# Two-layer causal transformer with layer norm and SiLU feed-forward, split float32r

A Trainium2 kernel in raw Bass, and a series of changes to it. Each change is traced through the code, then its result is given.

The kernel runs two layers over each of two batches, with `x` held in SBUF through both layers of a batch. Operands of the projections and the feed-forward are split into float32r high and low parts and each of those products is the sum of three matmuls; the scores stack the same three terms in one contraction, and the values are weighed in float32. Weights stream through two staging buffers that gpsimd splits into five ring slots. Two PSUM ring buffers carry transposes, projections, scores and gate/up tiles in the order of `ring_order`, with `ring_full` raised by the tensor engine and `ring_drained` by the vector engine; four more banks hold transposed scores, weighted values with their denominators, and output rows. Counting semaphores, most with targets that depend on `it`, order the engines and DMAs.

## The inputs

The reference program's inputs, by name, type and shape:

~~~text
L0_attn_a_x: float32 [2, 1024, 512]
L0_attn_a_W_qkv: float32 [1536, 512]
L0_attn_a_b_qkv: float32 [1536]
L0_attn_a_W_out: float32 [512, 512]
L0_attn_a_b_out: float32 [512]
L0_attn_b_w_qkv: float32 [512, 1536]
L0_attn_b_b_qkv: float32 [1536]
L0_attn_b_w_proj: float32 [512, 512]
L0_attn_b_b_proj: float32 [512]
L0_ffn_w_gate: float32 [2048, 512]
L0_ffn_w_up: float32 [2048, 512]
L0_ffn_w_down: float32 [512, 2048]
~~~

## The kernel

This version passes the check below.

~~~python
from contextlib import ExitStack
import concourse.bass as bass
from concourse import mybir
F32 = mybir.dt.float32
F32R = mybir.dt.float32r
BF16 = mybir.dt.bfloat16
ALU = mybir.AluOpType
ACT = mybir.ActivationFunctionType
P = 128
BATCH, TOKENS, DIM, HIDDEN, HEADS = 2, 1024, 512, 2048, 16
LAYERS = 2
HEAD = DIM // HEADS
SCALE = float(HEAD) ** -0.5
EPS = 1e-5
KT = DIM // P
TT = TOKENS // P
CHUNK = 512
CT = CHUNK // P
CHUNKS = TOKENS // CHUNK
GH = P // HEAD
GROUPS = HEADS // GH
UNITS = GROUPS * CHUNKS
BLOCK = 256
BT = BLOCK // P
BLOCKS = HIDDEN // BLOCK
STEPS = BLOCKS * CHUNKS
SLOT = 1024
V_SLOTS, QK_SLOT0, WO_SLOT0, FFN_SLOT0 = (0, 1), 2, 2 + GROUPS, 4 + GROUPS
SLOTS = FFN_SLOT0 + 3 * BLOCKS
RING_SLOTS = 5
SHIFT_AT, SHIFT = WO_SLOT0, (-SLOTS) % RING_SLOTS
def place(i):
    return (i + (SHIFT if i >= SHIFT_AT else 0)) % RING_SLOTS
def slot_before(i):
    return max((j for j in range(i) if place(j) == place(i)), default=None)
def unit(u):
    return u // CHUNKS, u % CHUNKS
def key_tiles(u):
    return CT * (unit(u)[1] + 1)
def ring_order():
    yield from (("ln1", 0), ("ln1", 1), ("v", 0), ("v", 1), ("proj", 0))
    yield from (("ln1", 2), ("ln1", 3), ("v", 2), ("v", 3))
    for u in range(UNITS):
        if u:
            yield ("proj", u)
        yield from (("s1", u, s) for s in range(GH * CT))
        yield ("mt", u)
    yield from (("ln2", 0), ("ln2", 1))
    for x in range(STEPS):
        yield from (("gu", x, t) for t in range(BT))
        if x == 0:
            yield from (("ln2", 2), ("ln2", 3))
RING = {name: n for n, name in enumerate(ring_order())}
RING_USES = len(RING)
assert RING_USES % 2 == 0 and SLOTS % 2 == 0
J_BASE = [sum(key_tiles(v) for v in range(u)) for u in range(UNITS)]
KEY_STEPS = sum(key_tiles(u) for u in range(UNITS))
S2_STEPS = GH * KEY_STEPS
ROWS = TT + STEPS * CT
HID_TILES = STEPS * BT
QK_DMAS = 2 * 3 * GH
def block_kernel(nc, x_in, attn_w, ffn_w, qk_bias, row_bias, out):
    with ExitStack() as ctx:
        def sb(name, shape, dt=F32):
            return ctx.enter_context(nc.sbuf_tensor(name, shape, dt))
        def sem(name):
            return ctx.enter_context(nc.semaphore(name))
        x = sb("x", [P, TT, DIM])
        xt_hi = sb("xt_hi", [P, KT, TOKENS], F32R)
        xt_lo = sb("xt_lo", [P, KT, TOKENS], F32R)
        v = sb("v", [P, TT, DIM])
        attn = sb("attn", [P, GROUPS, TOKENS])
        k_stack = sb("k_stack", [P, 3, GH, CHUNK], F32R)
        q_stack = sb("q_stack", [P, 2, GH, CHUNK], F32R)
        h_parts = q_stack[:, :, :, :].rearrange("p b (s t) n -> p b s t n", s=2)
        prob = sb("prob", [P, 2, GH, CHUNK])
        silu = prob[:, 0, 0:2, :]
        hidden = prob[:, 1, 0:2, :]
        qk_hi = sb("qk_hi", [P, 2, CHUNK], F32R)
        qk_lo = sb("qk_lo", [P, 2, CHUNK], F32R)
        mask_row = sb("mask_row", [P, TOKENS], BF16)
        xn = sb("xn", [P, 2, DIM])
        sum_out = xn[:, :, :].bitcast(BF16)
        w_hi = sb("w_hi", [P, RING_SLOTS, SLOT], F32R)
        w_lo = sb("w_lo", [P, RING_SLOTS, SLOT], F32R)
        w_stage = sb("w_stage", [P, 2, SLOT])
        recip = sb("recip", [P, CHUNK])
        bias_rows = sb("bias_rows", [P, 2, DIM])
        bias_qk = sb("bias_qk", [P, 2, GROUPS])
        ident = sb("ident", [P, P])
        ones = sb("ones", [P, HEAD])
        row_max = sb("row_max", [P, 2, GH * CT])
        nm_hi = sb("nm_hi", [GH * CT, P], F32R)
        nm_lo = sb("nm_lo", [GH * CT, P], F32R)
        stats = sb("stats", [P, TT, 6])
        mean_var = sb("mean_var", [P, TT, 2])
        var_eps = sb("var_eps", [P, TT])
        rstd = sb("rstd", [P, TT])
        minus_half = sb("minus_half", [P, CT])
        ring = [ctx.enter_context(nc.psum_tensor(f"ring{i}", [P, 2, CHUNK], F32)) for i in range(2)]
        bank = [ctx.enter_context(nc.psum_tensor(f"bank{i}", [P, CHUNK], F32)) for i in range(4)]
        out_bank, den_bank = bank[2], bank[3]
        x_loaded, x_stored, bias_loaded = sem("x_loaded"), sem("x_stored"), sem("bias_loaded")
        w_loaded = [sem("w_loaded0"), sem("w_loaded1")]
        qk_stacked = [sem("qk_stacked0"), sem("qk_stacked1")]
        max_stacked = [sem("max_stacked0"), sem("max_stacked1")]
        const_ready, w_split, w_hi_done = sem("const_ready"), sem("w_split"), sem("w_hi_done")
        rstd_ready, out_bias_added, mask_done = sem("rstd_ready"), sem("out_bias_added"), sem("mask_done")
        ring_full, s2_full, pv_done, rows_full = sem("ring_full"), sem("s2_full"), sem("pv_done"), sem("rows_full")
        xt_hi_ready, qk_hi_ready, prob_ready, silu_ready = (
            sem("xt_hi_ready"), sem("qk_hi_ready"), sem("prob_ready"), sem("silu_ready"))
        ring_drained, stats_done, var_ready, xn_ready = (
            sem("ring_drained"), sem("stats_done"), sem("var_ready"), sem("xn_ready"))
        max_ready, nm_hi_done, max_split, recip_done = (
            sem("max_ready"), sem("nm_hi_done"), sem("max_split"), sem("recip_done"))
        attn_ready, attn_hi_done, attn_split = sem("attn_ready"), sem("attn_hi_done"), sem("attn_split")
        h_hi_done, h_ready, rows_drained = sem("h_hi_done"), sem("h_ready"), sem("rows_drained")
        RING_CREDIT = 2
        def buffer_of(name):
            return ring[RING[name] % 2]
        def full(it, name):
            return it * RING_USES + RING[name] + 1
        def drained(it, name):
            return it * RING_USES + RING[name] + 1 + RING_CREDIT
        def buffer_free(it, name):
            return it * RING_USES + RING[name] - 1 + RING_CREDIT
        def stacked(it, u, each):
            return 16 * each * (it * (UNITS // 2) + u // 2 + 1)
        CONSTS = 5
        def wait_alone(eng, semaphore, value):
            if not isinstance(value, int):
                value = eng.snap(eng.to_reg(value))
            eng.wait_ge(const_ready, CONSTS)
            eng.wait_ge(semaphore, value)
        block = ctx.enter_context(nc.Block())
        @block.sync
        def _(sp):
            def load_weights(i, it, attn_src):
                if i >= 2 or it is not None:
                    wait_alone(sp, w_split, (0 if it is None else it * SLOTS) + i - 1)
                j = i % SLOTS
                src = attn_src[j] if j < FFN_SLOT0 else ffn_w[j - FFN_SLOT0]
                sp.dma_start(w_stage[:, j % 2, :], src).then_inc(w_loaded[j % 2], 16)
            def load_biases(layer):
                sp.dma_start(bias_qk[:, :, :], qk_bias[layer]).then_inc(bias_loaded, 16)
                for r in range(2):
                    sp.dma_start(bias_rows[:, r, :], row_bias[layer, r:r + 1, :].to_broadcast([P, DIM])
                                 ).then_inc(bias_loaded, 16)
            def stack_qk(it, u):
                wait_alone(sp, ring_drained, drained(it, ("proj", u)))
                done = qk_stacked[u % 2]
                for h in range(GH):
                    rows = slice(h * HEAD, (h + 1) * HEAD)
                    q, k = q_stack[:, u % 2, h, :], k_stack[:, u % 3, h, :]
                    for n, (qs, ks) in enumerate(((qk_hi, qk_hi), (qk_lo, qk_hi), (qk_hi, qk_lo))):
                        to = slice(n * HEAD, (n + 1) * HEAD)
                        sp.dma_start(q[to].bitcast(F32), qs[rows, 0, :].bitcast(F32)).then_inc(done, 16)
                        sp.dma_start(k[to].bitcast(F32), ks[rows, 1, :].bitcast(F32)).then_inc(done, 16)
            def stack_max(it, u):
                wait_alone(sp, max_split, it * UNITS + u + 1)
                for r, part in ((3 * HEAD, nm_hi), (3 * HEAD + 1, nm_lo)):
                    row = q_stack[r:r + 1, u % 2, :, :].rearrange("p h (t n) -> p (h t) n", n=P)
                    sp.dma_start(row.bitcast(F32), part[:, :].bitcast(F32)).then_inc(max_stacked[u % 2], 16)
            load_biases(0)
            for i in range(4):
                load_weights(i, None, attn_w[0])
            with sp.Fori(0, BATCH) as b:
                xb, ob = (t[b].rearrange("(t p) d -> p t d", p=P) for t in (x_in, out))
                for c in range(CHUNKS):
                    sp.dma_start(x[:, c * CT:(c + 1) * CT, :], xb[:, c * CT:(c + 1) * CT, :]).then_inc(x_loaded, 16)
                with sp.Fori(0, LAYERS) as layer:
                    it = b * LAYERS + layer
                    own, other = attn_w[layer], attn_w[1 - layer]
                    load_weights(4, it, own)
                    stack_qk(it, 0)
                    load_weights(5, it, own)
                    load_weights(6, it, own)
                    stack_max(it, 0)
                    load_weights(7, it, own)
                    for u in range(1, UNITS):
                        stack_qk(it, u)
                        stack_max(it, u)
                        if u == UNITS - 2:
                            load_weights(8, it, own)
                    for i in range(9, 12):
                        load_weights(i, it, own)
                    wait_alone(sp, out_bias_added, it * TT + TT)
                    load_biases(1 - layer)
                    for i in range(12, SLOTS + 4):
                        load_weights(i, it, own if i < SLOTS else other)
                wait_alone(sp, rows_drained, (b * LAYERS + LAYERS) * ROWS)
                for c in range(CHUNKS):
                    sp.dma_start(ob[:, c * CT:(c + 1) * CT, :], x[:, c * CT:(c + 1) * CT, :]).then_inc(x_stored, 16)
                wait_alone(sp, x_stored, b * 16 * CHUNKS + 16 * CHUNKS)
            for s in w_loaded:
                sp.wait_ge(s, 16 * (BATCH * LAYERS * SLOTS + 4) // 2)
            sp.wait_ge(bias_loaded, 48 * (BATCH * LAYERS + 1))
        @block.gpsimd
        def _(pool):
            def split_weights(it, i):
                j = i % SLOTS
                n = it * SLOTS + i
                wait_alone(pool, w_loaded[j % 2], (it * (SLOTS // 2) + i // 2 + 1) * 16)
                before = slot_before(j)
                if before is None and i >= SLOTS:
                    before = max(q for q in range(SLOTS) if place(q) == place(j))
                if before is not None:
                    after = last_product(before)
                    if after[0] == "rows":
                        wait_alone(pool, rows_full, it * ROWS + after[1] + 1)
                    else:
                        wait_alone(pool, ring_full, full(it, after))
                hi, lo, src = w_hi[:, place(j), :], w_lo[:, place(j), :], w_stage[:, j % 2, :]
                pool.tensor_scalar(hi, src, 1.0, 0.0, ALU.mult, ALU.add).then_inc(w_hi_done, 1)
                pool.wait_ge(w_hi_done, n + 1)
                pool.tensor_tensor(lo, src, hi.bitcast(F32), ALU.subtract).then_inc(w_split, 1)
            def last_product(i):
                if i in V_SLOTS:
                    return ("v", TT // 2 - 1)
                if i < WO_SLOT0:
                    return ("proj", (i - QK_SLOT0) * CHUNKS + CHUNKS - 1)
                if i < FFN_SLOT0:
                    return ("rows", TT - 1)
                b, part = divmod(i - FFN_SLOT0, 3)
                x_last = b * CHUNKS + CHUNKS - 1
                return ("rows", TT + x_last * CT + CT - 1) if part == 2 else ("gu", x_last, BT - 1)
            def inverse_deviation(it, ln, c):
                n = it * 2 * CHUNKS + ln * CHUNKS + c + 1
                pool.wait_ge(var_ready, n)
                t = slice(c * CT, (c + 1) * CT)
                pool.tensor_tensor(rstd[:, t], var_eps[:, t], minus_half[:, :], ALU.pow).then_inc(rstd_ready, 1)
            def mask_probs(it, u):
                for d in range(CT):
                    j = key_tiles(u) - CT + d
                    step = J_BASE[u] + j
                    wait_alone(pool, prob_ready, it * S2_STEPS + GH * (step + 1))
                    tile = prob[:, step % 2, :, d * P:(d + 1) * P]
                    pool.affine_select(out=tile, in_=tile, compare_op=ALU.is_ge, fill=0.0, base=0,
                                       pattern=[[0, GH], [1, P]], channel_multiplier=-1).then_inc(mask_done, 1)
            pool.memset(ident[:, :], 0.0).then_inc(const_ready, 1)
            pool.memset(mask_row[:, :], 0.0).then_inc(const_ready, 1)
            pool.memset(minus_half[:, :], -0.5).then_inc(const_ready, 1)
            pool.wait_ge(const_ready, 3)
            pool.affine_select(out=ident[:, :], in_=ident[:, :], compare_op=ALU.not_equal, fill=1.0, base=0,
                               pattern=[[-1, P]], channel_multiplier=1).then_inc(const_ready, 1)
            tri = mask_row[:, TOKENS - P:TOKENS]
            pool.affine_select(out=tri, in_=tri, compare_op=ALU.is_ge, fill=-3e38, base=0,
                               pattern=[[-1, P]], channel_multiplier=1).then_inc(const_ready, 1)
            for i in range(2):
                split_weights(0, i)
            with pool.Fori(0, BATCH * LAYERS) as it:
                inverse_deviation(it, 0, 0)
                split_weights(it, 2)
                inverse_deviation(it, 0, 1)
                for i in range(3, 6):
                    split_weights(it, i)
                pool.wait_ge(xn_ready, it * 2 * TT + TT)
                pool.wait_ge(bias_loaded, it * 48 + 48)
                for t in range(TT):
                    pool.tensor_tensor(x[:, t, :], x[:, t, :], bias_rows[:, 1, :], ALU.add).then_inc(out_bias_added, 1)
                for u in range(UNITS):
                    mask_probs(it, u)
                    if u == 5:
                        split_weights(it, 6)
                    if u == 6:
                        for i in range(7, 11):
                            split_weights(it, i)
                for c in range(CHUNKS):
                    inverse_deviation(it, 1, c)
                for i in range(11, SLOTS + 2):
                    split_weights(it, i)
        @block.scalar
        def _(act):
            with act.Fori(0, BATCH * LAYERS) as it:
                def xt_to_hi(name):
                    r = name[1]
                    act.wait_ge(ring_full, full(it, name))
                    src = buffer_of(name)[:, :, :].rearrange("p t (k n) -> p k t n", n=P)
                    dst = xt_hi[:, :, 2 * r * P:(2 * r + 2) * P].rearrange("p k (t n) -> p k t n", n=P)
                    act.activation(dst, src, ACT.Copy).then_inc(xt_hi_ready, 1)
                def qk_to_hi(u):
                    g, _ = unit(u)
                    act.wait_ge(ring_full, full(it, ("proj", u)))
                    if u:
                        act.wait_ge(qk_stacked[(u - 1) % 2], stacked(it, u - 1, QK_DMAS))
                    else:
                        act.wait_ge(bias_loaded, it * 48 + 48)
                    for w in range(2):
                        act.activation(qk_hi[:, w, :], buffer_of(("proj", u))[:, w, :], ACT.Identity,
                                       bias=bias_qk[:, w, g:g + 1]).then_inc(qk_hi_ready, 1)
                def exps(u):
                    for j in range(key_tiles(u)):
                        step = J_BASE[u] + j
                        off = max(0, j - CT * unit(u)[1]) * P
                        if step >= 2:
                            act.wait_ge(pv_done, it * KEY_STEPS + step - 1)
                        for h in range(GH):
                            n = GH * step + h
                            act.wait_ge(s2_full, it * S2_STEPS + n + 1)
                            act.activation(prob[:, step % 2, h, off:], bank[n % 2][:, off:], ACT.Exp,
                                           scale=SCALE).then_inc(prob_ready, 1)
                xt_to_hi(("ln1", 0))
                xt_to_hi(("ln1", 1))
                qk_to_hi(0)
                xt_to_hi(("ln1", 2))
                xt_to_hi(("ln1", 3))
                for u in range(UNITS):
                    if u + 1 < UNITS:
                        qk_to_hi(u + 1)
                    exps(u)
                xt_to_hi(("ln2", 0))
                xt_to_hi(("ln2", 1))
                for s in range(STEPS):
                    for t in range(BT):
                        n = s * BT + t
                        act.wait_ge(ring_full, full(it, ("gu", s, t)))
                        if n >= 2:
                            act.wait_ge(ring_drained, drained(it, ("gu", (n - 2) // BT, (n - 2) % BT)))
                        act.activation(silu[:, n % 2, :], buffer_of(("gu", s, t))[:, 0, :], ACT.Silu
                                       ).then_inc(silu_ready, 1)
                    if s == 0:
                        xt_to_hi(("ln2", 2))
                        xt_to_hi(("ln2", 3))
        @block.vector
        def _(dve):
            dve.memset(k_stack[3 * HEAD:3 * HEAD + 2, :, :, :].bitcast(F32), 1.0).then_inc(ring_drained, 1)
            dve.memset(ones[:, :], 1.0).then_inc(ring_drained, 1)
            dve.wait_ge(const_ready, CONSTS)
            def iteration(it):
                def tile_stats(t):
                    dve.bn_stats(stats[:, t, :], x[:, t, :]).then_inc(stats_done, 1)
                def chunk_variance(ln, c):
                    n = it * 2 * TT + ln * TT + (c + 1) * CT
                    wait_alone(dve, stats_done, 2 * n - CT)
                    for t in range(c * CT, (c + 1) * CT):
                        dve.bn_aggr(mean_var[:, t, :], stats[:, t, :]).then_inc(stats_done, 1)
                    dve.wait_ge(stats_done, 2 * n)
                    t = slice(c * CT, (c + 1) * CT)
                    dve.tensor_scalar(var_eps[:, t], mean_var[:, t, 1], EPS, None, ALU.add).then_inc(var_ready, 1)
                def normalise_pair(ln, r):
                    if r:
                        dve.wait_ge(ring_full, full(it, (f"ln{ln + 1}", r - 1)))
                    dve.wait_ge(rstd_ready, it * 2 * CHUNKS + ln * CHUNKS + 2 * r // CT + 1)
                    for t in (2 * r, 2 * r + 1):
                        dve.tensor_scalar(xn[:, t % 2, :], x[:, t, :], mean_var[:, t, 0:1], rstd[:, t:t + 1],
                                          ALU.subtract, ALU.mult).then_inc(xn_ready, 1)
                def xt_to_lo(ln, r):
                    name = (f"ln{ln + 1}", r)
                    dve.wait_ge(xt_hi_ready, it * TT + ln * (TT // 2) + r + 1)
                    for t in range(2):
                        cols = slice((2 * r + t) * P, (2 * r + t + 1) * P)
                        src = buffer_of(name)[:, t, :].rearrange("p (k n) -> p k n", n=P)
                        ins = dve.tensor_tensor(xt_lo[:, :, cols], src, xt_hi[:, :, cols].bitcast(F32), ALU.subtract)
                    ins.then_inc(ring_drained, 1)
                def take_v(r):
                    dve.wait_ge(ring_full, full(it, ("v", r)))
                    for t in range(2):
                        ins = dve.tensor_tensor(v[:, 2 * r + t, :], buffer_of(("v", r))[:, t, :], bias_rows[:, 0, :],
                                                ALU.add)
                    ins.then_inc(ring_drained, 1)
                def qk_to_lo(u):
                    g, _ = unit(u)
                    for w in range(2):
                        dve.wait_ge(qk_hi_ready, it * 2 * UNITS + 2 * u + w + 1)
                        ins = dve.scalar_tensor_tensor(qk_lo[:, w, :], buffer_of(("proj", u))[:, w, :],
                                                       bias_qk[:, w, g:g + 1], qk_hi[:, w, :].bitcast(F32),
                                                       ALU.add, ALU.subtract)
                    ins.then_inc(ring_drained, 1)
                def maxima(u):
                    _, c = unit(u)
                    for s in range(GH * CT):
                        keys = (c * CT + s % CT + 1) * P
                        src = buffer_of(("s1", u, s))[:, :, :].rearrange("p b n -> p (b n)")
                        wait_alone(dve, ring_full, full(it, ("s1", u, s)))
                        ins = dve.tensor_tensor_reduce(
                            out=sum_out[:, s % 2, 0:keys], in0=src[:, 0:keys], in1=mask_row[:, TOKENS - keys:],
                            scale=1.0, scalar=-3.3e38, op0=ALU.add, op1=ALU.max,
                            accum_out=row_max[:, u % 2, s:s + 1])
                        ins.then_inc(ring_drained, 1)
                    dve.wait_ge(ring_full, full(it, ("mt", u)))
                    src = buffer_of(("mt", u))[0:GH * CT, 0, 0:P]
                    if u:
                        dve.wait_ge(max_stacked[(u - 1) % 2], stacked(it, u - 1, 2))
                    dve.tensor_scalar(nm_hi[:, :], src, -1.0, None, ALU.mult).then_inc(nm_hi_done, 1)
                    dve.wait_ge(nm_hi_done, it * UNITS + u + 1)
                    dve.scalar_tensor_tensor(nm_lo[:, :], src, -1.0, nm_hi[:, :].bitcast(F32), ALU.mult,
                                             ALU.subtract).then_inc(max_split, 1)
                    dve.wait_ge(max_split, it * UNITS + u + 1)
                    dve.tensor_copy(row_max[0:1, u % 2, 0:1], row_max[0:1, u % 2, 0:1]).then_inc(ring_drained, 1)
                def normalise_attn(u):
                    g, c = unit(u)
                    dve.wait_ge(pv_done, it * KEY_STEPS + J_BASE[u] + key_tiles(u))
                    if u:
                        dve.wait_ge(attn_ready, it * UNITS + u)
                    dve.reciprocal(recip[:, :], den_bank[:, :]).then_inc(recip_done, 1)
                    dve.wait_ge(recip_done, it * UNITS + u + 1)
                    dve.tensor_tensor(attn[:, g, c * CHUNK:(c + 1) * CHUNK], out_bank[:, :], recip[:, :], ALU.mult
                                      ).then_inc(attn_ready, 1)
                def split_attn(u):
                    g, c = unit(u)
                    cols = slice(c * CHUNK, (c + 1) * CHUNK)
                    dve.wait_ge(attn_ready, it * UNITS + u + 1)
                    dve.tensor_copy(xt_hi[:, g, cols], attn[:, g, cols]).then_inc(attn_hi_done, 1)
                    dve.wait_ge(attn_hi_done, it * UNITS + u + 1)
                    dve.tensor_tensor(xt_lo[:, g, cols], attn[:, g, cols], xt_hi[:, g, cols].bitcast(F32),
                                      ALU.subtract).then_inc(attn_split, 1)
                def add_rows(row, t, b):
                    dve.wait_ge(rows_full, it * ROWS + row + 1)
                    dve.tensor_tensor(x[:, t, :], x[:, t, :], bank[b][:, :], ALU.add).then_inc(rows_drained, 1)
                def hidden_parts(s, t):
                    n = s * BT + t
                    dve.wait_ge(silu_ready, it * HID_TILES + n + 1)
                    if n >= 2:
                        dve.wait_ge(h_ready, it * HID_TILES + n - 1)
                    dve.tensor_tensor(hidden[:, n % 2, :], silu[:, n % 2, :], buffer_of(("gu", s, t))[:, 1, :], ALU.mult
                                      ).then_inc(ring_drained, 1)
                    dve.wait_ge(ring_drained, drained(it, ("gu", s, t)))
                    hi = h_parts[:, s % 2, 0, t, :]
                    dve.tensor_copy(hi, hidden[:, n % 2, :]).then_inc(h_hi_done, 1)
                    dve.wait_ge(h_hi_done, it * HID_TILES + n + 1)
                    dve.tensor_tensor(h_parts[:, s % 2, 1, t, :], hidden[:, n % 2, :], hi.bitcast(F32), ALU.subtract
                                      ).then_inc(h_ready, 1)
                def down_rows(s):
                    for t in range(CT):
                        add_rows(TT + s * CT + t, s % CHUNKS * CT + t, t)
                for c in range(CHUNKS):
                    for t in range(c * CT, (c + 1) * CT):
                        tile_stats(t)
                    chunk_variance(0, c)
                normalise_pair(0, 0)
                normalise_pair(0, 1)
                xt_to_lo(0, 0)
                xt_to_lo(0, 1)
                normalise_pair(0, 2)
                dve.wait_ge(bias_loaded, it * 48 + 48)
                take_v(0)
                take_v(1)
                qk_to_lo(0)
                normalise_pair(0, 3)
                xt_to_lo(0, 2)
                xt_to_lo(0, 3)
                take_v(2)
                take_v(3)
                maxima(0)
                for u in range(UNITS):
                    if u + 1 < UNITS:
                        qk_to_lo(u + 1)
                    if u:
                        normalise_attn(u - 1)
                    if u + 1 < UNITS:
                        maxima(u + 1)
                for u in range(UNITS - 1):
                    split_attn(u)
                normalise_attn(UNITS - 1)
                split_attn(UNITS - 1)
                dve.wait_ge(out_bias_added, it * TT + TT)
                for c in range(CHUNKS):
                    for t in range(c * CT, (c + 1) * CT):
                        add_rows(t, t, t % 2)
                        dve.wait_ge(rows_drained, it * ROWS + t + 1)
                        tile_stats(t)
                    chunk_variance(1, c)
                normalise_pair(1, 0)
                normalise_pair(1, 1)
                xt_to_lo(1, 0)
                xt_to_lo(1, 1)
                normalise_pair(1, 2)
                for s in range(STEPS):
                    for t in range(BT):
                        hidden_parts(s, t)
                    if s == 0:
                        normalise_pair(1, 3)
                        xt_to_lo(1, 2)
                        xt_to_lo(1, 3)
                    else:
                        down_rows(s - 1)
                down_rows(STEPS - 1)
            with dve.Fori(0, BATCH) as b:
                with dve.Fori(0, LAYERS) as layer:
                    dve.wait_ge(x_loaded, b * 16 * CHUNKS + 16 * CHUNKS)
                    iteration(b * LAYERS + layer)
        @block.tensor
        def _(pe):
            pe.wait_ge(const_ready, CONSTS)
            pe.wait_ge(ring_drained, RING_CREDIT)
            def iteration(it):
                def three(dst, terms, last_inc=None):
                    n = len(terms)
                    for k, (ah, al, bh, bl) in enumerate(terms):
                        pe.matmul(dst, ah, bh, start=k == 0, stop=False)
                        pe.matmul(dst, ah, bl, start=False, stop=False)
                        ins = pe.matmul(dst, al, bh, start=False, stop=k == n - 1)
                    return ins
                def w_part(slot, cols):
                    i = place(slot)
                    return w_hi[:, i, cols], w_lo[:, i, cols]
                def xt_part(k, cols):
                    return xt_hi[:, k, cols], xt_lo[:, k, cols]
                def transpose_pair(ln, r):
                    name = (f"ln{ln + 1}", r)
                    pe.wait_ge(ring_drained, buffer_free(it, name))
                    pe.wait_ge(xn_ready, it * 2 * TT + ln * TT + 2 * r + 2)
                    for t in range(2):
                        for k in range(KT):
                            ins = pe.transpose(buffer_of(name)[:, t, k * P:(k + 1) * P], xn[:, t, k * P:(k + 1) * P],
                                               ident[:, :])
                    ins.then_inc(ring_full, 1)
                def v_pair(r):
                    pe.wait_ge(ring_drained, buffer_free(it, ("v", r)))
                    pe.wait_ge(ring_drained, drained(it, ("ln1", r)))
                    pe.wait_ge(w_split, it * SLOTS + V_SLOTS[1] + 1)
                    for t in range(2):
                        cols = slice((2 * r + t) * P, (2 * r + t + 1) * P)
                        terms = [(*xt_part(k, cols), *w_part(V_SLOTS[k // 2], slice(k % 2 * DIM, (k % 2 + 1) * DIM)))
                                 for k in range(KT)]
                        ins = three(buffer_of(("v", r))[:, t, :], terms)
                    ins.then_inc(ring_full, 1)
                def project_qk(u):
                    g, c = unit(u)
                    pe.wait_ge(ring_drained, buffer_free(it, ("proj", u)))
                    pe.wait_ge(ring_drained, drained(it, ("ln1", 2 * c + 1)))
                    pe.wait_ge(w_split, it * SLOTS + QK_SLOT0 + g + 1)
                    cols = slice(c * CHUNK, (c + 1) * CHUNK)
                    for w in range(2):
                        terms = [(*w_part(QK_SLOT0 + g, slice((2 * k + w) * P, (2 * k + w + 1) * P)), *xt_part(k, cols))
                                 for k in range(KT)]
                        ins = three(buffer_of(("proj", u))[:, w, :], terms)
                    ins.then_inc(ring_full, 1)
                def keys_of(u, chunk):
                    return (u - unit(u)[1] + chunk) % 3
                def scores(u, s):
                    _, c = unit(u)
                    h, t = divmod(s, CT)
                    if s == 0:
                        pe.wait_ge(qk_stacked[u % 2], stacked(it, u, QK_DMAS))
                        if c:
                            pe.wait_ge(qk_stacked[(u - 1) % 2], stacked(it, u - 1, QK_DMAS))
                    pe.wait_ge(ring_drained, buffer_free(it, ("s1", u, s)))
                    q = q_stack[0:3 * HEAD, u % 2, h, t * P:(t + 1) * P]
                    for kc in range(c + 1):
                        n = CHUNK if kc < c else (t + 1) * P
                        ins = pe.matmul(buffer_of(("s1", u, s))[:, kc, 0:n], q,
                                        k_stack[0:3 * HEAD, keys_of(u, kc), h, 0:n], start=True, stop=True)
                    ins.then_inc(ring_full, 1)
                def transpose_max(u):
                    pe.wait_ge(ring_drained, buffer_free(it, ("mt", u)))
                    pe.wait_ge(ring_drained, drained(it, ("s1", u, GH * CT - 1)))
                    pe.transpose(buffer_of(("mt", u))[0:GH * CT, 0, 0:P], row_max[:, u % 2, :], ident[:, :]
                                 ).then_inc(ring_full, 1)
                def scores_t(u, j, h):
                    _, c = unit(u)
                    n = GH * (J_BASE[u] + j) + h
                    off = max(0, j - CT * c) * P
                    if j == 0 and h == 0:
                        pe.wait_ge(max_stacked[u % 2], stacked(it, u, 2))
                    if n >= 2:
                        pe.wait_ge(prob_ready, it * S2_STEPS + n - 1)
                    rows = slice(0, 3 * HEAD + 2)
                    pe.matmul(bank[n % 2][:, off:], k_stack[rows, keys_of(u, j // CT), h, j % CT * P:(j % CT + 1) * P],
                              q_stack[rows, u % 2, h, off:], start=True, stop=True).then_inc(s2_full, 1)
                def weigh_values(u, j):
                    g, c = unit(u)
                    step = J_BASE[u] + j
                    last = j == key_tiles(u) - 1
                    d = j - CT * c
                    off = max(0, d) * P
                    pe.wait_ge(prob_ready, it * S2_STEPS + GH * (step + 1))
                    if d >= 0:
                        pe.wait_ge(mask_done, it * UNITS * CT + u * CT + d + 1)
                    if j == 0 and u:
                        pe.wait_ge(attn_ready, it * UNITS + u)
                    for dst, src in ((out_bank, None), (den_bank, ones)):
                        for h in range(GH):
                            rows = slice(h * HEAD, (h + 1) * HEAD)
                            a = v[:, j, g * P + h * HEAD:g * P + (h + 1) * HEAD] if src is None else src[:, :]
                            ins = pe.matmul(dst[rows, off:], a, prob[:, step % 2, h, off:], start=j == 0, stop=last,
                                            tile_position=(0, h * HEAD))
                    ins.then_inc(pv_done, 1)
                def project_out(t):
                    if t >= 2:
                        pe.wait_ge(rows_drained, it * ROWS + t - 1)
                    if t % CT == 0:
                        pe.wait_ge(attn_split, it * UNITS + (UNITS - 1 if t < CT else UNITS))
                        pe.wait_ge(w_split, it * SLOTS + WO_SLOT0 + 2)
                    cols = slice(t * P, (t + 1) * P)
                    terms = [(*xt_part(g, cols), *w_part(WO_SLOT0 + g // 2, slice(g % 2 * DIM, (g % 2 + 1) * DIM)))
                             for g in range(GROUPS)]
                    three(bank[t % 2][:, :], terms).then_inc(rows_full, 1)
                def gate_up(s):
                    b, c = divmod(s, CHUNKS)
                    cols = slice(c * CHUNK, (c + 1) * CHUNK)
                    if b == 0:
                        pe.wait_ge(ring_drained, drained(it, ("ln2", 2 * c + 1)))
                    if c == 0:
                        pe.wait_ge(w_split, it * SLOTS + FFN_SLOT0 + 3 * b + 2)
                    for t in range(BT):
                        pe.wait_ge(ring_drained, buffer_free(it, ("gu", s, t)))
                        for w in range(2):
                            terms = [(*w_part(FFN_SLOT0 + 3 * b + w, slice(k * BLOCK + t * P, k * BLOCK + (t + 1) * P)),
                                      *xt_part(k, cols)) for k in range(KT)]
                            ins = three(buffer_of(("gu", s, t))[:, w, :], terms)
                        ins.then_inc(ring_full, 1)
                def down(s):
                    b, c = divmod(s, CHUNKS)
                    pe.wait_ge(h_ready, it * HID_TILES + (s + 1) * BT)
                    if c == 0:
                        pe.wait_ge(w_split, it * SLOTS + FFN_SLOT0 + 3 * b + 3)
                    for t in range(CT):
                        row = TT + s * CT + t
                        pe.wait_ge(rows_drained, it * ROWS + (TT if s == 0 else row - CT + 1))
                        tok = slice(t * P, (t + 1) * P)
                        terms = [(h_parts[:, s % 2, 0, i, tok], h_parts[:, s % 2, 1, i, tok],
                                  *w_part(FFN_SLOT0 + 3 * b + 2, slice(i * DIM, (i + 1) * DIM))) for i in range(BT)]
                        three(bank[t][:, :], terms).then_inc(rows_full, 1)
                transpose_pair(0, 0)
                transpose_pair(0, 1)
                v_pair(0)
                v_pair(1)
                project_qk(0)
                transpose_pair(0, 2)
                transpose_pair(0, 3)
                v_pair(2)
                v_pair(3)
                for s in range(GH * CT):
                    scores(0, s)
                transpose_max(0)
                LEAD = 2 * GH
                for u in range(UNITS):
                    if u + 1 < UNITS:
                        project_qk(u + 1)
                    if u:
                        weigh_values(u - 1, key_tiles(u - 1) - 1)
                    steps = [(j, h) for j in range(key_tiles(u)) for h in range(GH)]
                    done = 0
                    for n, (j, h) in enumerate(steps):
                        scores_t(u, j, h)
                        if h == GH - 1 and j:
                            weigh_values(u, j - 1)
                        if u + 1 < UNITS and n + 1 >= LEAD:
                            upto = (n + 1 - LEAD) * GH * CT // (len(steps) - LEAD)
                            for s in range(done, upto):
                                scores(u + 1, s)
                            done = upto
                    if u + 1 < UNITS:
                        transpose_max(u + 1)
                weigh_values(UNITS - 1, key_tiles(UNITS - 1) - 1)
                for t in range(TT):
                    project_out(t)
                transpose_pair(1, 0)
                transpose_pair(1, 1)
                for s in range(STEPS):
                    gate_up(s)
                    if s == 0:
                        transpose_pair(1, 2)
                        transpose_pair(1, 3)
                    else:
                        down(s - 1)
                down(STEPS - 1)
            with pe.Fori(0, BATCH * LAYERS) as it:
                iteration(it)
def lay_out(np, L0_attn_a_x, L0_attn_a_W_qkv, L0_attn_a_b_qkv, L0_attn_a_W_out, L0_attn_a_b_out, L0_attn_b_w_qkv,
            L0_attn_b_b_qkv, L0_attn_b_w_proj, L0_attn_b_b_proj, L0_ffn_w_gate, L0_ffn_w_up, L0_ffn_w_down):
    def row_pairs(w):
        return np.asarray(w).reshape(2, 2, P, DIM).transpose(0, 2, 1, 3).reshape(2, P, SLOT)
    def attn_slots(qkv, proj):
        q, k = (qkv[:, n * DIM:(n + 1) * DIM].reshape(KT, P, GROUPS, 1, P) for n in range(2))
        qk = np.concatenate([q, k], 3).transpose(2, 1, 0, 3, 4).reshape(GROUPS, P, SLOT)
        return np.concatenate([row_pairs(qkv[:, 2 * DIM:]), qk, row_pairs(proj)])
    def column_blocks(w):
        return w.reshape(KT, P, BLOCKS, BLOCK).transpose(2, 1, 0, 3).reshape(BLOCKS, 1, P, SLOT)
    down = L0_ffn_w_down.T.reshape(BLOCKS, 1, BT, P, DIM).transpose(0, 1, 3, 2, 4).reshape(BLOCKS, 1, P, SLOT)
    ffn = np.concatenate([column_blocks(L0_ffn_w_gate.T), column_blocks(L0_ffn_w_up.T), down], 1)
    qkv_biases = (L0_attn_a_b_qkv, L0_attn_b_b_qkv)
    return {
        "x_in": L0_attn_a_x,
        "attn_w": np.stack([attn_slots(L0_attn_a_W_qkv.T, L0_attn_a_W_out.T),
                            attn_slots(L0_attn_b_w_qkv, L0_attn_b_w_proj)]),
        "ffn_w": ffn.reshape(3 * BLOCKS, P, SLOT),
        "qk_bias": np.stack([b[:2 * DIM].reshape(2, GROUPS, P).transpose(2, 0, 1) for b in qkv_biases]),
        "row_bias": np.stack([np.stack([b[2 * DIM:], o])
                              for b, o in zip(qkv_biases, (L0_attn_a_b_out, L0_attn_b_b_proj))]),
    }
def kernel(**inputs):
    import numpy as np
    import concourse.bacc as bacc
    from concourse.bass_utils import run_bass_kernel_spmd
    nc = bacc.Bacc("TRN2", target_bir_lowering=False, num_devices=1)
    laid = {n: np.ascontiguousarray(a) for n, a in lay_out(np, **{n: np.asarray(a) for n, a in inputs.items()}).items()}
    args = [nc.dram_tensor(n, a.shape, mybir.dt.from_np(a.dtype), kind="ExternalInput").ap() for n, a in laid.items()]
    out = nc.dram_tensor("out", (BATCH, TOKENS, DIM), F32, kind="ExternalOutput").ap()
    block_kernel(nc, *args, out)
    r = run_bass_kernel_spmd(nc, [laid], core_ids=[0])
    return r.results[0]["out"]
~~~

## The check

Each version is built for the chip and then run in the instruction-level simulator with its race detector on. The run must end, and the outputs must be finite and agree with the reference within bounds. A version can fail by a data race (a PSUM bank conflict among them), a semaphore race, a deadlock, NaN or inf, wrong values, a read of memory that it has not written, or a refusal by the build. The simulator fills memory that was never written with NaN and refuses most reads of bytes that still belong to an earlier tile.

## Change 1, to the kernel above

~~~diff
--- before.py
+++ after.py
@@ -184,14 +184,14 @@
                             load_weights(8, it, own)
                     for i in range(9, 12):
                         load_weights(i, it, own)
-                    wait_alone(sp, out_bias_added, it * TT + TT)
+                    sp.wait_ge(out_bias_added, it * TT + TT)
                     load_biases(1 - layer)
                     for i in range(12, SLOTS + 4):
                         load_weights(i, it, own if i < SLOTS else other)
-                wait_alone(sp, rows_drained, (b * LAYERS + LAYERS) * ROWS)
+                sp.wait_ge(rows_drained, (b * LAYERS + LAYERS) * ROWS)
                 for c in range(CHUNKS):
                     sp.dma_start(ob[:, c * CT:(c + 1) * CT, :], x[:, c * CT:(c + 1) * CT, :]).then_inc(x_stored, 16)
-                wait_alone(sp, x_stored, b * 16 * CHUNKS + 16 * CHUNKS)
+                sp.wait_ge(x_stored, b * 16 * CHUNKS + 16 * CHUNKS)
             for s in w_loaded:
                 sp.wait_ge(s, 16 * (BATCH * LAYERS * SLOTS + 4) // 2)
             sp.wait_ge(bias_loaded, 48 * (BATCH * LAYERS + 1))
@@ -200,16 +200,16 @@
             def split_weights(it, i):
                 j = i % SLOTS
                 n = it * SLOTS + i
-                wait_alone(pool, w_loaded[j % 2], (it * (SLOTS // 2) + i // 2 + 1) * 16)
+                pool.wait_ge(w_loaded[j % 2], (it * (SLOTS // 2) + i // 2 + 1) * 16)
                 before = slot_before(j)
                 if before is None and i >= SLOTS:
                     before = max(q for q in range(SLOTS) if place(q) == place(j))
                 if before is not None:
                     after = last_product(before)
                     if after[0] == "rows":
-                        wait_alone(pool, rows_full, it * ROWS + after[1] + 1)
+                        pool.wait_ge(rows_full, it * ROWS + after[1] + 1)
                     else:
-                        wait_alone(pool, ring_full, full(it, after))
+                        pool.wait_ge(ring_full, full(it, after))
                 hi, lo, src = w_hi[:, place(j), :], w_lo[:, place(j), :], w_stage[:, j % 2, :]
                 pool.tensor_scalar(hi, src, 1.0, 0.0, ALU.mult, ALU.add).then_inc(w_hi_done, 1)
                 pool.wait_ge(w_hi_done, n + 1)
~~~

The change replaces `wait_alone` with a plain `wait_ge` at three places on the sync engine and at the three waits in `split_weights` on gpsimd. Two things are to be checked: whether the waits on `w_loaded` and on `rows_full` or `ring_full` both hold back `tensor_scalar`, and whether the sync engine's loop-dependent waits still hold back the bias loads and the transfers of `x`.

In `split_weights` the wait on `w_loaded[j % 2]` and the one on `rows_full` or `ring_full` stand one after the other before `pool.tensor_scalar(hi, src, 1.0, 0.0, ALU.mult, ALU.add)`. Each blocks gpsimd's own stream, so both hold it back. The targets are unchanged, and `pool.wait_ge(w_hi_done, n + 1)` in the same function has the same plain, loop-dependent form. The dropped `const_ready` wait guarded nothing here, because the two instructions touch only `w_stage`, `w_hi` and `w_lo`.

On sync, `sp.wait_ge(out_bias_added, it * TT + TT)` still needs all 8 gpsimd additions before `load_biases` overwrites `bias_rows`. The `ring_drained` wait in `stack_qk` for unit 7 has by then covered `take_v` and the last reads of `bias_qk`. The `rows_drained` target is `(b * LAYERS + LAYERS) * ROWS`, two layers of 72 rows, so the stores of `x` follow every `add_rows` of the batch. `x_stored` gains 32 per batch from two DMAs, and its wait still precedes the next load of `x`.

Verdict: it passes the check.

Result: the version passed the check.

## Change 2, to the kernel above

~~~diff
--- before.py
+++ after.py
@@ -390,8 +390,6 @@
                 def normalise_attn(u):
                     g, c = unit(u)
                     dve.wait_ge(pv_done, it * KEY_STEPS + J_BASE[u] + key_tiles(u))
-                    if u:
-                        dve.wait_ge(attn_ready, it * UNITS + u)
                     dve.reciprocal(recip[:, :], den_bank[:, :]).then_inc(recip_done, 1)
                     dve.wait_ge(recip_done, it * UNITS + u + 1)
                     dve.tensor_tensor(attn[:, g, c * CHUNK:(c + 1) * CHUNK], out_bank[:, :], recip[:, :], ALU.mult
~~~

The change removes from `normalise_attn` the wait on `attn_ready` that preceded the reciprocal for every unit after the first. Two things are to be checked: whether the `pv_done` wait implies that the previous unit's multiply has finished reading `recip` before the reciprocal rewrites it, and whether `split_attn` reads each part of `attn` only after its write has completed.

`normalise_attn(u)` waits for `pv_done` at `it * KEY_STEPS + J_BASE[u] + key_tiles(u)`, which counts every `weigh_values` step of unit `u`. Before the matmuls of step 0 the tensor engine runs `pe.wait_ge(attn_ready, it * UNITS + u)` for every `u` above 0. That count is reached by the `u`-th multiply of the iteration, unit `u - 1`, when it has finished reading `recip` and `out_bank`. The Trainium skill's page "TensorE: Matmul & The Clock Gate" states that matmuls complete in program order, so `pv_done` cannot reach its target before that multiply is done. The reciprocal's rewrite of `recip` is ordered through the tensor engine, and the removed wait repeated this.

For unit 0 of a later iteration, `split_attn(UNITS - 1)` has already waited for `attn_ready` at `it * UNITS + 8`.

`split_attn(u)` keeps `dve.wait_ge(attn_ready, it * UNITS + u + 1)`. Each multiply increments `attn_ready` once and units run in order, so that count includes the write of block `g`, `c` that `tensor_copy` then reads.

Verdict: it passes the check.

Result: the version passed the check.

## Change 3, on top of change 2

~~~diff
--- before.py
+++ after.py
@@ -371,6 +371,8 @@
                     for s in range(GH * CT):
                         keys = (c * CT + s % CT + 1) * P
                         src = buffer_of(("s1", u, s))[:, :, :].rearrange("p b n -> p (b n)")
+                        if s >= 2:
+                            dve.wait_ge(ring_drained, drained(it, ("s1", u, s - 2)))
                         wait_alone(dve, ring_full, full(it, ("s1", u, s)))
                         ins = dve.tensor_tensor_reduce(
                             out=sum_out[:, s % 2, 0:keys], in0=src[:, 0:keys], in1=mask_row[:, TOKENS - keys:],
@@ -473,9 +475,10 @@
                     else:
                         down_rows(s - 1)
                 down_rows(STEPS - 1)
+                dve.wait_ge(rows_drained, it * ROWS + ROWS)
             with dve.Fori(0, BATCH) as b:
+                wait_alone(dve, x_loaded, b * 16 * CHUNKS + 16 * CHUNKS)
                 with dve.Fori(0, LAYERS) as layer:
-                    dve.wait_ge(x_loaded, b * 16 * CHUNKS + 16 * CHUNKS)
                     iteration(b * LAYERS + layer)
         @block.tensor
         def _(pe):
~~~

The change adds a `ring_drained` wait in `maxima` from the third score tile on, ends `iteration` with a `rows_drained` wait, and moves the `x_loaded` wait from each layer to each batch. Two things are to be checked: whether the `ring_drained` target in `maxima` is reached by increments already issued, and whether every read of `x` follows its load and the previous layer's `add_rows`.

`ring_drained` starts with two memset increments and then gains one per ring use, all from vector and in the order of `ring_order`. Nine uses precede `("s1", 0, 0)`, so in the first iteration `drained(it, ("s1", u, s - 2))` for unit 0 is 9 + (s - 2) + 1 + 2 = s + 10. Before the reduce of tile `s`, vector has issued 2 + 9 + s = s + 11 increments. Later units and iterations shift both numbers alike, since `qk_to_lo(u + 1)` precedes `maxima(u + 1)`. The wait asks only for work that vector issued earlier, so it always ends.

`x_loaded` gains 32 per batch from two DMAs, and the moved wait asks for `b * 16 * CHUNKS + 16 * CHUNKS`, 32 or 64, before the first `bn_stats` of a batch. The second layer reads what `add_rows` wrote: 8 output rows and 16 steps of 4 make `ROWS` 72, and `dve.wait_ge(rows_drained, it * ROWS + ROWS)` holds until all have completed. Gpsimd's bias addition to `x` follows `xn_ready`, hence the load too.

Verdict: it passes the check.

Result: the version passed the check.
